# A change to a kernel

A Trainium2 kernel in raw Bass. Each change is traced through the code before it is run; then its result is given, and at the end why.

## The inputs

The reference program's inputs, by name, type and shape:

~~~text
x: float32 [8, 1024, 128]
adj: float32 [8, 1024, 1024]
L0_gnn_W1: float32 [5, 128, 256]
L0_gnn_b1: float32 [5, 256]
L0_gnn_W2: float32 [5, 256, 128]
L0_gnn_b2: float32 [5, 128]
L0_gnn_fusion_w: float32 [5]
L1_gnn_epsilon: float32 []
L1_gnn_W1: float32 [128, 512]
L1_gnn_b1: float32 [512]
L1_gnn_rms_weight: float32 [512]
L1_gnn_W2: float32 [512, 128]
L1_gnn_b2: float32 [128]
L2_gnn_gamma: float32 [128]
L2_gnn_beta: float32 [128]
L2_gnn_W_self: float32 [128, 128]
L2_gnn_W_neigh: float32 [128, 128]
L3_gnn_W: float32 [128, 128]
L3_gnn_b: float32 [128]
~~~

## The kernel

This version passes the check below. Parts that the changes do not touch are left out, as marked.

~~~python
from contextlib import ExitStack
import numpy as np
import concourse.bass as bass
from concourse import mybir
B, N, D, HID = 8, 1024, 128, 512
P = 128
NB = N // P
HB = NB // 2
HALF = N // 2
KH = HID // P
G0, T0, S0 = 5, 2, 32
E0 = 256
N0 = 25
XS = 3
RS = 4
GROUPS = [list(range(25)), [0, 1, 2, 3, 4, 5, 6, 7, 8], [0, 9, 10, 11, 12, 13, 14], [6, 7, 8, 12, 13, 14],
          [3, 4, 5, 9, 10, 11]]
F32 = mybir.dt.float32
F32R = mybir.dt.float32r
ALU = mybir.AluOpType
ACT = mybir.ActivationFunctionType
AX = mybir.AxisListType
def cnt(graph, per_graph, c):
    return graph * per_graph + c
def need(eng, sem, value):
    if isinstance(value, int) and value <= 0:
        return
    eng.wait_ge(sem, value)
def build(nc, t_in, out):
    x_d, adjT_d = t_in["x"], t_in["adjT"]
    x0_d = nc.dram_tensor("x_layer0", (T0, P, D), F32).ap()
    with ExitStack() as ctx:
        def sb(name, shape, dt=F32, where=ctx):
            return where.enter_context(nc.sbuf_tensor(name, shape, dt))
        def sem(name):
            return ctx.enter_context(nc.semaphore(name))
        def bank(name):
            return ctx.enter_context(nc.psum_tensor(name, [P, HALF], F32))
        acc12 = [bank("acc12_0"), bank("acc12_1")]
        acc3 = [bank("acc3_0"), bank("acc3_1")]
        hid = [bank("hid_0"), bank("hid_1")]
        turn = bank("turn")
        mlp = bank("mlp")
        p1_bank = [turn, mlp]
        X = sb("X", [P, XS * N])
# ... lines 46 to 48 left out
        aggH, aggL = v2H, v2L = sb("v2H", [P, N], F32R), sb("v2L", [P, N], F32R)
# ... lines 50 to 72 left out
        stat6 = sb("stat6", [P, HB, 6])
        ln = ["ln1", "ln2a", "ln2b", "ln3"]
        def small(name, *shape):
            return {k: [sb(f"{name}_{k}_{g}", [P, *shape]) for g in range(2)] for k in ln}
# ... lines 77 to 84 left out
        rrms = sb("rrms", [P, 2])
        deg = sb("deg", [P, 16])
        dnz = sb("dnz", [P, 16])
        dz = sb("dz", [P, 16])
# ... lines 89 to 92 left out
        def sb0(name, shape, dt=F32):
            return sb(name, shape, dt, early)
# ... lines 95 to 144 left out
        sc_kept = sem("scales_kept")
        rs_mm, deg_steps, deg_pow = sem("rs_mm"), sem("deg_steps"), sem("deg_pow")
        ln_steps = {k: sem(k + "_steps") for k in ln}
        pow_done = {k: sem(k + "_pow") for k in ln}
        ln_rstd = {k: sem(k + "_rstd") for k in ln}
        relu_done = {k: sem(k + "_relu") for k in ("ln1", "ln2a")}
        h3_done = [sem("h3_done_0"), sem("h3_done_1")]
        vH = {k: sem(f"v{k}_hi") for k in (1, 2, 3)}
# ... lines 153 to 163 left out
        xnT_mm, xnT_copied, p1_mm, p1_copied, p2_mm = (sem(s) for s in ("xnT_mm", "xnT_copied", "p1_mm", "p1_copied", "p2_mm"))
        z_done, xz_done, sp_steps, x2_done = sem("z_done"), sem("x_relu_z"), sem("softplus_steps"), sem("x2_done")
        hT_mm, hT_copied, t3_mm, v3_steps = sem("hT_mm"), sem("hT_copied"), sem("t3_mm"), sem("v3_steps")
        oT_mm, o_scaled, x3_done = sem("oT_mm"), sem("o_scaled"), sem("x3_done")
        stored = [sem("stored_0"), sem("stored_1")]
        def xcols(graph, k0, k):
            return X[:, bass.ds((graph % XS) * N + k0 * D, k * D)]
        def tile_cols(graph, j, c0, c):
            return bass.ds(((graph + 1) % 2) * (NB * N) + j * N + c0, c)
        def blk(ap, k):
            return ap[:, k * D:(k + 1) * D]
        def by_block(ap):
            return ap.rearrange("p (k d) -> p k d", d=D)
        def over_blocks(ap, k=HB):
            return ap[:, :].unsqueeze(1).broadcast_to([P, k, D])
# ... lines 179 to 208 left out
            def load_x(c):
                sp.dma_start(by_block(xcols(c, 0, NB)),
                             x_d[bass.ds(c, 1)].rearrange("a (k p) d -> p (a k) d", p=P)).then_inc(xm_in, 16)
            def load_x0(c):
                sp.wait_ge(xm_in, cnt(c, 16, 16))
                sp.dma_start(xcols(c, 0, 1)[0:N0, :],
                             x0_d.rearrange("t (b n) d -> (t b) n d", n=S0)[bass.ds(c, 1), 0:N0, :]
                             .rearrange("a n d -> (a n) d")).then_inc(x0_in, 16)
            def load_tiles(c, j0, j1):
                for j in range(j0, j1):
                    if j >= RS:
                        sp.wait_ge(lo_ready, cnt(c, NB, (j - RS) // 2 * 2 + 2))
                    elif j == 0 and (not isinstance(c, int) or c):
                        sp.wait_ge(lo_ready, cnt(c - 1, NB, NB))
                        sp.wait_ge(summed, cnt(c - 1, 2 * (NB - 1), 2 * (NB - 1)))
                    sp.dma_start(raw[:, j % RS, :],
                                 adjT_d[bass.ds(c, 1), j * P:(j + 1) * P, :].rearrange("a p n -> p (a n)")
                                 ).then_inc(raw_in[j % RS], 16)
            def store(p):
                for g in range(2):
                    sp.wait_ge(x3_done, cnt(p, 2, g + 1))
                    sp.dma_start(out[bass.ds(p, 1), g * HALF:(g + 1) * HALF, :].rearrange("a (k p) d -> p (a k) d", p=P),
                                 by_block(xcols(p, g * HB, HB))).then_inc(stored[g], 16)
# ... lines 232 to 243 left out
        def _(pe):
            mm = nc.tensor.matmul
            def layer0():
# ... lines 247 to 251 left out
                for tt in range(T0):
                    pe.wait_ge(s0_dve, 8 + tt)
                    m = ma[:, tt, :, :].rearrange("p g n -> p (g n)")
                    mm(acc3[tt][:, :], h0[:, tt, :], m[:, 0:HALF], start=True, stop=True)
                    mm(hid[tt][:, 0:P], h0[:, tt, :], m[:, HALF:], start=True, stop=True).then_inc(s0_pe, 1)
                pe.wait_ge(l0_w, 16)
# ... lines 258 to 288 left out
            def a1_start(j):
                pe.wait_ge(lo_ready, j + 1)
                a_tile(0, acc12, 1, v1H, v1L, j, False)
            def split_mm(dst, sH, sL, mH, mL, start, stop):
                mm(dst, sH, mH, start=start, stop=False)
                mm(dst, sH, mL, start=False, stop=False)
                return mm(dst, sL, mH, start=False, stop=stop)
            def a_tile(graph, acc, which, H, L, j, last_stop):
                first = 1 if which == 1 and isinstance(graph, int) and graph == 0 else 0
                if j == HB or j == first:
                    pe.wait_ge(vH[which], cnt(graph, 2, j // HB + 1))
                    pe.wait_ge(vL[which], cnt(graph, 2, j // HB + 1))
                for g in range(2):
                    last = split_mm(acc[g][:, :], blk(H, j), blk(L, j), adjH[:, tile_cols(graph, j, g * HALF, HALF)],
                                    adjL[:, tile_cols(graph, j, g * HALF, HALF)], j == first, last_stop and j == NB - 1)
                    if last_stop and j == NB - 1 and which == 2:
                        last.then_inc(a2_mm, 1)
                return last
# ... lines 307 to 332 left out
            def phase_q(b, p):
                for s in range(NB + 3):
                    if b is not None and s < NB:
                        if s % HB == 0:
                            pe.wait_ge(agg_lo, cnt(b, 2, s // HB + 1))
                        if s >= 2:
                            pe.wait_ge(weighted, cnt(b, NB, s - 1))
                            pe.wait_ge(squared, cnt(b, NB, s - 1))
                        elif p is not None:
                            pe.wait_ge(z_done, cnt(p, 2, s + 1))
                        split_mm(hid[s % 2][:, :], blk(aggH, s), blk(aggL, s), w1H[:, :], w1L[:, :], True, False)
                        mm(hid[s % 2][:, :], onesR[:, :], b1R[:, :], start=False, stop=True).then_inc(w1_mm, 1)
                    if p is not None and s in (1, 4):
                        layer3_turn(b, p, s // 4)
                    if b is not None and s in (1, 2):
                        if s == 1:
                            pe.wait_ge(summed, cnt(b, 2 * (NB - 1), 2 * (NB - 1)))
                        for k in range((s - 1) * HB, s * HB):
                            last = mm(acc3[1][:, k:k + 1], blk(rowsum, k), ones[:, :], start=True, stop=True)
                        last.then_inc(rs_mm, 1)
                    if p is not None and s in (3, 5):
                        layer3_transform(b, p, s // 2 - 1)
                    if p is not None and b is not None and s >= NB:
                        a3_tiles(p, s - NB, s - NB + 1)
                    if b is not None and 2 <= s <= NB + 1:
                        k = s - 2
                        pe.wait_ge(silu_done, cnt(b, NB, k + 1))
                        if k >= 1:
                            pe.wait_ge(sT_copied, cnt(b, NB, k))
                        elif p is not None:
                            pe.wait_ge(p1_copied, cnt(p, 2, 1))
                        for h in range(KH):
                            last = nc.tensor.transpose(blk(turn, h), blk(u[k % 2], h), ident[:, :])
                        last.then_inc(turn_mm, 1)
                    if b is not None and s >= 3:
                        k = s - 3
                        pe.wait_ge(sT_copied, cnt(b, NB, k + 1))
                        if k >= 1:
                            pe.wait_ge(x1_done, cnt(b, NB, k))
                        elif p is not None:
                            pe.wait_ge(p1_copied, cnt(p, 2, 2))
                        for h in range(KH):
                            last = mm(mlp[:, 0:D], blk(sT, h), blk(w2, h), start=(h == 0), stop=(h == KH - 1))
                        last.then_inc(w2_mm, 1)
            def a3_tiles(p, j0, j1):
                for j in range(j0, j1):
                    if j == 0:
                        pe.wait_ge(v3_steps, cnt(p, 4, 4))
                    a_tile(p, acc3, 3, v3H, v3L, j, True).then_inc(a3_tile, 1)
            def a3_by_halves(p):
                for g in range(2):
                    for j in range(NB):
# ... lines 385 to 387 left out
                        cols = tile_cols(p, j, g * HALF, HALF)
                        last = split_mm(acc3[g][:, :], blk(v3H, j), blk(v3L, j), adjH[:, cols], adjL[:, cols],
                                        j == 0, j == NB - 1)
                        if g == 1 and j == 1:
# ... lines 392 to 394 left out
            def output_turn(p, g):
                pe.wait_ge(o_copied if g == 0 else o_copied2, cnt(p, 1, 1))
                for k in range(HB):
                    last = nc.tensor.transpose(blk(acc3[g], k), blk(colT, g * HB + k), ident[:, :])
                last.then_inc(oT_mm, 1)
            def layer3_turn(b, p, g):
                pe.wait_ge(h3_done[g], cnt(p, 1, 1))
                if g == 0:
                    if b is None:
                        pe.wait_ge(o_scaled, cnt(p - 1, 2, 2))
                else:
                    pe.wait_ge(hT_copied, cnt(p, 2, g))
                for k in range(HB):
                    last = nc.tensor.transpose(blk(acc3[0], k), blk(t[g], k), ident[:, :])
                last.then_inc(hT_mm, 1)
            def layer3_transform(b, p, g):
                pe.wait_ge(hT_copied, cnt(p, 2, g + 1))
                if g == 1:
                    pe.wait_ge(v3_steps, cnt(p, 4, 1))
                elif b is not None:
                    pe.wait_ge(deg_steps, cnt(b, 4, 1))
                else:
                    pe.wait_ge(p1_copied, cnt(p, 2, 2))
                for k in range(HB):
                    last = mm(blk(acc3[1] if b is not None else mlp, k), blk(fT, k), w3[:, :], start=True, stop=True)
                last.then_inc(t3_mm, 1)
            def xn_turn(b, g):
                pe.wait_ge(xn_steps, cnt(b, 4, 2 * g + 2))
                pe.wait_ge(weighted, cnt(b, NB, NB - 1 + g))
                pe.wait_ge(squared, cnt(b, NB, NB - 1 + g))
                for k in range(HB):
                    last = nc.tensor.transpose(blk(hid[g], k), blk(xn, k), ident[:, :])
                last.then_inc(xnT_mm, 1)
            def xn_self(b, g):
                pe.wait_ge(xnT_copied, cnt(b, 2, g + 1))
                if g == 0:
                    pe.wait_ge(sT_copied, cnt(b, NB, NB))
                else:
                    pe.wait_ge(x1_done, cnt(b, NB, NB))
                for k in range(HB):
                    last = mm(blk(p1_bank[g], k), blk(fT, k), wsum[:, :], start=True, stop=True)
                last.then_inc(p1_mm, 1)
# ... lines 437 to 467 left out
        def _(act):
# ... lines 469 to 475 left out
            def split_hi(c, j):
                act.wait_ge(raw_in[j % RS], cnt(c, 16 * (NB // RS), 16 * (j // RS + 1)))
                if j < NB - 2 and (not isinstance(c, int) or c >= 2):
                    act.wait_ge(a3_tile, cnt(c - 2, NB, j + 1))
                if j == 0 and (not isinstance(c, int) or c >= 1):
                    act.wait_ge(deg_steps, cnt(c - 1, 4, 3))
                a(adjH[:, tile_cols(c, j, 0, N)], raw[:, j % RS, :], ACT.Copy,
                  accum_out=deg[:, NB + j:NB + j + 1]).then_inc(hi_ready, 1)
            def layer0():
                split_hi(0, 0)
# ... lines 486 to 490 left out
                for tt in range(T0):
                    act.wait_ge(s0_pe, 2 + tt)
                    a(gt1[:, tt, 0:HALF], acc3[tt][:, :], ACT.Copy)
                    a(gt1[:, tt, HALF:], hid[tt][:, 0:P], ACT.Copy).then_inc(gt1_copied, 1)
                    split_hi(0, 2 + tt)
                for s in range(G0 + 2):
# ... lines 497 to 504 left out
                    if s >= 2:
                        r = s - 2
                        act.wait_ge(out_scaled, r + 1)
                        a(o0[:, 1, :], o0[:, 0, :], ACT.Relu, scale=cw[:, r:r + 1]).then_inc(out_weighted, 1)
                    if s < 2:
                        relu("ln1", 0, s)
                        v_hi(1, v1H, 0, s, relu_done["ln1"], s + 1)
                    if 2 <= s < 2 + NB - RS:
                        split_hi(0, RS + s - 2)
            def first_block():
                act.wait_ge(first_rstd, 1)
                a(blk(t1[0], 0), xcols(0, 0, 1), ACT.Relu, scale=rstd["ln1"][0][:, 0:1],
                  bias=shift["ln1"][0][:, 0:1]).then_inc(first_relu, 1)
                act.wait_ge(first_relu, 1)
                a(v1H[:, 0:D], blk(t1[0], 0), ACT.Copy).then_inc(first_hi, 1)
            def relu(kind, graph, g):
                act.wait_ge(ln_rstd[kind], cnt(graph, 2, g + 1))
                dst = t1[g] if kind == "ln1" else t[g]
                for k in range(HB):
                    last = a(blk(dst, k), xcols(graph, g * HB + k, 1), ACT.Relu, scale=rstd[kind][g][:, k:k + 1],
                             bias=shift[kind][g][:, k:k + 1])
                last.then_inc(relu_done[kind], 1)
            def v_hi(which, H, graph, g, ready, value):
                act.wait_ge(ready, value)
                a(H[:, g * HALF:(g + 1) * HALF], (t1 if which == 1 else t)[g][:, :], ACT.Copy).then_inc(vH[which], 1)
            def phase_p(b, p):
                if p is not None:
                    act.wait_ge(nb_copied2, cnt(p, 1, 1))
                    for g in range(2):
                        act.wait_ge(p1_mm, cnt(p, 2, g + 1))
                        a(z[g][:, :], p1_bank[g][:, :], ACT.Copy).then_inc(p1_copied, 1)
                    a(warm[:, :], ones[:, :], ACT.Exp)
                    if b is not None:
                        for j in range(NB - 2, NB):
                            split_hi(b, j)
                    for g in range(2):
                        act.wait_ge(z_done, cnt(p, 2, g + 1))
                        a(t[g][:, :], z[g][:, :], ACT.Abs).then_inc(sp_steps, 1)
                    for g in range(2):
                        act.wait_ge(sp_steps, cnt(p, 6, 1 + g))
                        a(t[g][:, :], t[g][:, :], ACT.Exp, scale=-1.0).then_inc(sp_steps, 1)
                    for g in range(2):
                        act.wait_ge(sp_steps, cnt(p, 6, 3 + g))
                        a(t[g][:, :], t[g][:, :], ACT.Ln, bias=1.0).then_inc(sp_steps, 1)
                if b is not None:
                    a(warm[:, :], ones[:, :], ACT.Silu)
                    agg_hi_part(b, 0)
                if p is not None:
                    act.wait_ge(ln_steps["ln3"], cnt(p, 6, 3))
                    for k in range(HB):
                        last = a(blk(t[0], k), xcols(p, k, 1), ACT.Relu, bias=negmean["ln3"][0][:, k:k + 1])
                    last.then_inc(h3_done[0], 1)
            def agg_hi_part(b, g):
                act.wait_ge(a1_mm, cnt(b, 2, g + 1))
                a(aggH[:, g * HALF:(g + 1) * HALF], acc12[g][:, :], ACT.Copy).then_inc(agg_hi, 1)
            def phase_q(b, p, c):
                for s in range(NB + 2):
                    if b is not None and s < NB:
                        act.wait_ge(w1_mm, cnt(b, NB, s + 1))
                        if s >= 2:
                            act.wait_ge(msq, cnt(b, NB, s - 1))
                        if not isinstance(b, int) or b or s:
                            act.wait_ge(squared, cnt(b, NB, s))
                        a(junk[:, :], hid[s % 2][:, :], ACT.Square, scale=HID ** -0.5,
                          accum_out=ss[:, s % 2:s % 2 + 1]).then_inc(squared, 1)
                        if s == 1:
                            agg_hi_part(b, 1)
                    if p is not None and s in (1, 4):
                        turn3_copy(p, s // 4)
                    if b is not None and 1 <= s <= NB:
                        k = s - 1
                        act.wait_ge(rms, cnt(b, NB, k + 1))
                        act.wait_ge(weighted, cnt(b, NB, k + 1))
                        a(u[k % 2][:, :], u[k % 2][:, :], ACT.Silu, scale=rrms[:, k % 2:k % 2 + 1]).then_inc(silu_done, 1)
                    if b is not None and 2 <= s <= NB + 1:
                        k = s - 2
                        act.wait_ge(turn_mm, cnt(b, NB, k + 1))
                        if k >= 1:
                            act.wait_ge(w2_mm, cnt(b, NB, k))
                        a(sT[:, :], turn[:, :], ACT.Copy).then_inc(sT_copied, 1)
                    if b is not None and s == NB:
                        relu("ln2a", b, 0)
            def turn3_copy(p, g):
                act.wait_ge(hT_mm, cnt(p, 2, g + 1))
                if g == 1:
                    act.wait_ge(t3_mm, cnt(p, 2, 1))
                else:
                    act.wait_ge(p1_mm, cnt(p, 2, 2))
                a(fT[:, :], acc3[0][:, :], ACT.Copy).then_inc(hT_copied, 1)
            def phase_r(b, p, c):
                if c is not None:
                    for j in range(3):
                        split_hi(c, j)
                if b is not None:
                    v_hi(2, v2H, b, 0, v2_scaled, cnt(b, 2, 1))
                    relu("ln2a", b, 1)
                if c is not None:
                    split_hi(c, 3)
                if p is not None:
                    act.wait_ge(a3_tile, cnt(p, NB, NB if b is not None else 1))
                    a(colT[:, 0:HALF], acc3[0][:, :], ACT.Copy).then_inc(o_copied, 1)
                if b is not None:
                    act.wait_ge(xnT_mm, cnt(b, 2, 1))
                    if p is not None:
                        act.wait_ge(t3_mm, cnt(p, 2, 2))
                    a(fT[:, :], hid[0][:, :], ACT.Copy).then_inc(xnT_copied, 1)
                if b is not None:
                    v_hi(2, v2H, b, 1, v2_scaled, cnt(b, 2, 2))
                if c is not None:
                    for j in range(4, NB - 2):
                        split_hi(c, j)
                    for g in range(2):
                        relu("ln1", c, g)
                    for g in range(2):
                        v_hi(1, v1H, c, g, relu_done["ln1"], cnt(c, 2, g + 1))
                if b is not None:
                    act.wait_ge(xnT_mm, cnt(b, 2, 2))
                    act.wait_ge(p1_mm, cnt(b, 2, 1))
                    a(fT[:, :], hid[1][:, :], ACT.Copy).then_inc(xnT_copied, 1)
                    act.wait_ge(a2_mm, cnt(b, 2, 1))
                    if p is not None:
                        act.wait_ge(oT_mm, cnt(p, 2, 2))
                    a(colT[:, 0:HALF], acc12[0][:, :], ACT.Copy).then_inc(nb_copied, 1)
            layer0()
            first_block()
            phase_p(0, None)
            phase_q(0, None, 1)
            phase_r(0, None, 1)
            with act.Fori(1, B - 1) as i:
                phase_p(i, i - 1)
                phase_q(i, i - 1, i + 1)
                phase_r(i, i - 1, i + 1)
            phase_p(B - 1, B - 2)
            phase_q(B - 1, B - 2, None)
            phase_r(B - 1, B - 2, None)
            phase_p(None, B - 1)
            phase_q(None, B - 1, None)
            phase_r(None, B - 1, None)
        @block.vector
        def _(dve):
            v = nc.vector
            def setup():
                v.memset(ones[:, :], 1.0)
                v.memset(rms_eps[:, :], 1e-6)
                v.memset(power[:, :], -0.5).then_inc(const_ready, 1)
            def layer0():
                dve.wait_ge(l0_in, 16 * 3)
                i2 = ident[:, :].unsqueeze(1).broadcast_to([P, T0, P])
                v.tensor_tensor(adj0, adj0, i2, ALU.add).then_inc(s0_dve, 1)
                for tt in range(T0):
                    last = v.bn_stats(st0[:, tt, :], xr[:, tt, :])
                last.then_inc(s0_dve, 1)
                v.tensor_reduce(fmx[:, 0:1], fus[:, :], AX.X, ALU.max).then_inc(s0_dve, 1)
                dve.wait_ge(s0_dve, 3)
                for tt in range(T0):
                    v.bn_aggr(mv0[:, tt, :], st0[:, tt, :])
                v.tensor_scalar(fmx[:, 1:2], fmx[:, 0:1], -1.0, None, ALU.mult).then_inc(s0_dve, 1)
                dve.wait_ge(s0_dve, 4)
                v.tensor_scalar(ve0[:, :], mv0[:, :, 1], 1e-5, None, ALU.add).then_inc(s0_dve, 1)
                dve.wait_ge(s0_pe, 1)
                v.tensor_tensor(dg0[:, 0, :].rearrange("p (t g) -> p t g", g=G0),
                                acc12[0][:, 0:T0 * G0].rearrange("p (t g) -> p t g", g=G0),
                                member.unsqueeze(1).broadcast_to([P, T0, G0]), ALU.mult).then_inc(s0_own, 1)
                dve.wait_ge(s0_own, 1)
                v.tensor_scalar(dg0[:, 1, :], dg0[:, 0, :], 0.0, None, ALU.not_equal)
                v.tensor_scalar(dg0[:, 2, :], dg0[:, 0, :], 0.0, None, ALU.is_equal).then_inc(s0_own, 1)
                dve.wait_ge(s0_own, 2)
                v.tensor_tensor(dg0[:, 2, :], dg0[:, 2, :], dg0[:, 0, :], ALU.add).then_inc(s0_dve, 1)
                dve.wait_ge(s0_pool, 1)
                for tt in range(T0):
                    last = v.tensor_scalar(h0[:, tt, :], xr[:, tt, :], mv0[:, tt, 0:1], rs0[:, tt:tt + 1],
                                           ALU.subtract, ALU.mult)
                last.then_inc(s0_dve, 1)
                dve.wait_ge(s0_pool, 2)
                v.tensor_tensor(di0[:, :], dg0[:, 3, :], dg0[:, 1, :], ALU.mult).then_inc(s0_own, 1)
                dve.wait_ge(s0_own, 3)
                for tt in range(T0):
                    v.tensor_tensor(ma[:, tt, :, :], adj0[:, tt, :].unsqueeze(1).broadcast_to([P, G0, P]),
                                    di0[:, tt * G0:(tt + 1) * G0].unsqueeze(2).broadcast_to([P, G0, P]), ALU.mult
                                    ).then_inc(s0_dve, 1)
                dve.wait_ge(s0_act, 1)
                v.reciprocal(fsum[:, 1:2], fsum[:, 0:1]).then_inc(s0_own, 1)
                dve.wait_ge(s0_own, 4)
                v.scalar_tensor_tensor(cw[:, :], fex[:, :], fsum[:, 1:2], member, ALU.mult, ALU.mult
                                       ).then_inc(s0_dve, 1)
                dve.wait_ge(xm_in, 16)
                for g in range(2):
                    stats("ln1", 0, g, xsrc(0, g))
                split_lo(0, 0)
                dve.wait_ge(l0_b, 16)
                for s in range(G0 + 2):
                    if s < G0:
                        dve.wait_ge(c1_mm, s + 1)
                        need(dve, g2_mm, s - 1)
                        for tt in range(T0):
                            q = tt * G0 + s
                            cols = slice(tt * E0, (tt + 1) * E0)
                            last = v.scalar_tensor_tensor(h10[:, s % 2, cols], hid[s % 2][:, cols], di0[:, q:q + 1],
                                                          b10[:, s * E0:(s + 1) * E0], ALU.mult, ALU.add)
                        last.then_inc(c1_scaled, 1)
                    if s >= 2:
                        r = s - 2
                        dve.wait_ge(out_mm, r + 1)
                        need(dve, out_weighted, r)
                        for tt in range(T0):
                            q = tt * G0 + r
                            last = v.scalar_tensor_tensor(o0[:, 0, tt * D:(tt + 1) * D], blk(mlp, tt), di0[:, q:q + 1],
                                                          b20[:, r * D:(r + 1) * D], ALU.mult, ALU.add)
                        last.then_inc(out_scaled, 1)
                    if s < RS - 1:
                        split_lo(0, s + 1)
                    if s in (3, 4):
                        v_lo(1, v1H, v1L, 0, s - 3)
                    if s >= 5:
                        weights(s - 3)
                    if s >= 2:
                        dve.wait_ge(out_weighted, r + 1)
                        v.tensor_tensor(in0[:, 0:T0 * D], in0[:, 0:T0 * D], o0[:, 1, :], ALU.add).then_inc(x0_added, 1)
                        if 3 <= s < G0 + 1:
                            split_lo(0, RS + s - 3)
                        dve.wait_ge(x0_added, r + 1)
            def first_block():
                v.tensor_copy(xcols(0, 0, 1)[0:N0, :], xr[0:N0, 0, :]).then_inc(x0_in, 16)
                dve.wait_ge(x0_in, 16)
                v.bn_stats(stat6[:, 0, :], xcols(0, 0, 1)).then_inc(first_steps, 1)
                dve.wait_ge(first_steps, 1)
                v.bn_aggr(mv["ln1"][0][:, 0, :], stat6[:, 0, :]).then_inc(first_steps, 1)
                dve.wait_ge(first_steps, 2)
                v.tensor_scalar(negmean["ln1"][0][:, 0:1], mv["ln1"][0][:, 0, 0:1], -1.0, None, ALU.mult)
                v.tensor_scalar(veps["ln1"][0][:, 0:1], mv["ln1"][0][:, 0, 1:2], 1e-5, None, ALU.add
                                ).then_inc(first_steps, 1)
                split_lo(0, NB - 1)
                weights(4)
                weights(5)
                dve.wait_ge(first_hi, 1)
                v.tensor_tensor(v1L[:, 0:D], blk(t1[0], 0), v1H[:, 0:D].bitcast(F32), ALU.subtract).then_inc(first_lo, 1)
            def weights(step):
                if step == 2:
                    dve.wait_ge(w_in, 16 * 5)
                    v.tensor_tensor(wsum[:, :], wself[:, :], wneigh, ALU.add)
                    v.tensor_copy(w1H[:, :], w1[:, :])
                    v.tensor_scalar(epsI[:, :], ident[:, :], eps[:, 0:1], None, ALU.mult)
                    v.tensor_copy(b1hi[:, :], b1r2[:, :])
                    v.tensor_copy(onesR[:, :], ones[0:2, :].broadcast_to([2, P])).then_inc(const_ready, 1)
                    return
                dve.wait_ge(const_ready, step - 1)
                if step == 3:
                    v.tensor_copy(epsH[:, :], epsI[:, :])
                    v.tensor_tensor(w1L[:, :], w1[:, :], w1H[:, :].bitcast(F32), ALU.subtract).then_inc(const_ready, 1)
                elif step == 4:
                    v.tensor_tensor(b1lo[:, :], b1r2[:, :], b1hi[:, :].bitcast(F32), ALU.subtract)
                    v.tensor_tensor(epsL[:, :], epsI[:, :], epsH[:, :].bitcast(F32), ALU.subtract).then_inc(const_ready, 1)
                elif step == 5:
                    v.tensor_scalar(b1lo[:, :], b1lo[:, :], ident[0:2, 1:2], None, ALU.mult).then_inc(const_ready, 1)
                elif step == 6:
                    v.scalar_tensor_tensor(b1R[:, :], b1hi[:, :].bitcast(F32), ident[0:2, 0:1], b1lo[:, :],
                                           ALU.mult, ALU.add).then_inc(const_ready, 1)
            def split_lo(c, j):
                dve.wait_ge(hi_ready, cnt(c, NB, j + 1))
                if j < RS and j % 2:
                    dve.wait_ge(summed, cnt(c, 2 * (NB - 1), 2 * j))
                cols = tile_cols(c, j, 0, N)
                v.tensor_tensor(adjL[:, cols], raw[:, j % RS, :], adjH[:, cols].bitcast(F32), ALU.subtract
                                ).then_inc(lo_ready, 1)
            def stats(kind, graph, g, source):
                steps = ln_steps[kind]
                v.tensor_copy(tick[:, 0:1], power[:, 0:1])
                for k in range(HB):
                    last = v.bn_stats(stat6[:, k, :], source(k))
                last.then_inc(steps, 1)
                dve.wait_ge(steps, cnt(graph, 6, 3 * g + 1))
                v.tensor_copy(tick[:, 1:2], power[:, 0:1])
                for k in range(HB):
                    last = v.bn_aggr(mv[kind][g][:, k, :], stat6[:, k, :])
                last.then_inc(steps, 1)
                dve.wait_ge(steps, cnt(graph, 6, 3 * g + 2))
                v.tensor_scalar(negmean[kind][g][:, :], mv[kind][g][:, :, 0], -1.0, None, ALU.mult)
                v.tensor_scalar(veps[kind][g][:, :], mv[kind][g][:, :, 1], 1e-5, None, ALU.add).then_inc(steps, 1)
            def v_lo(which, H, L, graph, g):
                dve.wait_ge(vH[which], cnt(graph, 2, g + 1))
                cols = slice(g * HALF, (g + 1) * HALF)
                v.tensor_tensor(L[:, cols], (t1 if which == 1 else t)[g][:, :], H[:, cols].bitcast(F32), ALU.subtract).then_inc(vL[which], 1)
            def xsrc(graph, g):
                return lambda k: xcols(graph, g * HB + k, 1)
            def tsrc(g):
                return lambda k: blk(t[g], k)
            def degrees(b):
                dve.wait_ge(rs_mm, cnt(b, 2, 2))
                v.tensor_copy(deg[:, 0:NB], acc3[1][:, 0:NB]).then_inc(deg_steps, 1)
                dve.wait_ge(deg_steps, cnt(b, 4, 1))
                dve.wait_ge(hi_ready, cnt(b, NB, NB))
                v.tensor_scalar(dz[:, :], deg[:, :], 0.0, None, ALU.is_equal)
                v.tensor_scalar(dnz[:, 0:NB], deg[:, 0:NB], 0.0, None, ALU.not_equal)
                v.tensor_scalar(dnz[:, NB:], deg[:, NB:], 0.0, -1.0, ALU.not_equal, ALU.mult).then_inc(deg_steps, 1)
                dve.wait_ge(deg_steps, cnt(b, 4, 2))
                v.tensor_tensor(dsafe[:, :], deg[:, :], dz[:, :], ALU.add).then_inc(deg_steps, 1)
            def agg_lo_part(b, g):
                dve.wait_ge(agg_hi, cnt(b, 2, g + 1))
                cols = slice(g * HALF, (g + 1) * HALF)
                v.tensor_tensor(aggL[:, cols], acc12[g][:, :], aggH[:, cols].bitcast(F32), ALU.subtract).then_inc(agg_lo, 1)
            def degrees_end(b):
                dve.wait_ge(deg_pow, cnt(b, 1, 1))
                v.tensor_tensor(sc_b[:, :], dpow[:, :], dnz[:, :], ALU.mult).then_inc(deg_steps, 1)
            def phase_p(b, p, c):
                if p is not None:
                    v.tensor_copy(sc_p[:, :], sc_b[:, :]).then_inc(sc_kept, 1)
                    dve.wait_ge(sc_kept, cnt(p, 1, 1))
                    for g in range(2):
                        dve.wait_ge(p1_copied, cnt(p, 2, g + 1))
                        dve.wait_ge(p2_mm, cnt(p, 2, g + 1))
                        for k in range(HB):
                            n = g * HB + k
                            last = v.scalar_tensor_tensor(blk(z[g], k), blk(hid[g], k), sc_p[:, NB + n:NB + n + 1],
                                                          blk(z[g], k), ALU.mult, ALU.add)
                        last.then_inc(z_done, 1)
                        dve.wait_ge(z_done, cnt(p, 2, g + 1))
                        v.scalar_tensor_tensor(xcols(p, g * HB, HB), z[g][:, :], 0.0, xcols(p, g * HB, HB),
                                               ALU.max, ALU.add).then_inc(xz_done, 1)
                    if b is not None:
                        for j in range(NB - 2, NB):
                            split_lo(b, j)
                if c is not None:
                    for g in range(2):
                        stats_1(c, g)
                if p is not None:
                    for g in range(2):
                        if b is not None and g == 1:
                            agg_lo_part(b, 0)
                        dve.wait_ge(sp_steps, cnt(p, 6, 5 + g))
                        v.tensor_tensor(xcols(p, g * HB, HB), xcols(p, g * HB, HB), t[g][:, :], ALU.add
                                        ).then_inc(x2_done, 1)
                        dve.wait_ge(x2_done, cnt(p, 2, g + 1))
                        stats("ln3", p, g, xsrc(p, g))
                elif b is not None:
                    agg_lo_part(b, 0)
            def phase_q(b, p, c):
                for s in range(NB + 3):
                    if b is not None and s < NB:
                        dve.wait_ge(w1_mm, cnt(b, NB, s + 1))
                        if s >= 2:
                            dve.wait_ge(turn_mm, cnt(b, NB, s - 1))
                        dve.wait_ge(squared, cnt(b, NB, s + 1))
                        v.tensor_tensor(u[s % 2][:, :], hid[s % 2][:, :], wrms[:, :], ALU.mult).then_inc(weighted, 1)
                        if s == 1:
                            agg_lo_part(b, 1)
                    if b is not None and s == 2:
                        degrees(b)
                    if b is not None and s >= 3:
                        k = s - 3
                        dve.wait_ge(w2_mm, cnt(b, NB, k + 1))
                        if k == 0:
                            dve.wait_ge(xb2, cnt(b, 1, 1))
                        v.tensor_tensor(xcols(b, k, 1), xcols(b, k, 1), mlp[:, 0:D], ALU.add).then_inc(x1_done, 1)
                    if p is not None and s == 2:
                        for k in range(HB):
                            last = v.tensor_scalar(blk(t[1], k), xcols(p, HB + k, 1), mv["ln3"][1][:, k, 0:1], 0.0,
                                                   ALU.subtract, ALU.max)
                        last.then_inc(h3_done[1], 1)
                    if p is not None and s in (3, 5):
                        g = s // 2 - 1
                        dve.wait_ge(pow_done["ln3"], cnt(p, 2, g + 1))
                        dve.wait_ge(t3_mm, cnt(p, 2, g + 1))
                        for k in range(HB):
                            bank3 = acc3[1] if b is not None else mlp
                            last = v.scalar_tensor_tensor(blk(t[g], k), blk(bank3, k), rstd["ln3"][g][:, k:k + 1],
                                                          b3bc, ALU.mult, ALU.add)
                        last.then_inc(v3_steps, 1)
                        dve.wait_ge(v3_steps, cnt(p, 4, 2 * g + 1))
                        for k in range(HB):
                            n = g * HB + k
                            last = v.tensor_scalar(blk(t[g], k), blk(t[g], k), sc_p[:, n:n + 1], None, ALU.mult)
                        last.then_inc(v3_steps, 1)
                    if p is not None and s in (4, 6):
                        g = s // 2 - 2
                        dve.wait_ge(v3_steps, cnt(p, 4, 2 * g + 2))
                        v.tensor_copy(v3H[:, g * HALF:(g + 1) * HALF], t[g][:, :]).then_inc(vH[3], 1)
                        v_lo(3, v3H, v3L, p, s // 2 - 2)
                    if b is not None and s == HB + 3:
                        dve.wait_ge(x1_done, cnt(b, NB, HB))
                        stats("ln2a", b, 0, xsrc(b, 0))
                    if b is not None and s == NB + 1:
                        xn_norm(b, 0)
            def xn_norm(b, g):
                dve.wait_ge(relu_done["ln2a"], cnt(b, 2, g + 1))
                stats("ln2b", b, g, tsrc(g))
                for k in range(HB):
                    last = v.scalar_tensor_tensor(blk(t[g], k), blk(t[g], k), mv["ln2b"][g][:, k, 0:1], gam[:, :],
                                                  ALU.subtract, ALU.mult)
                last.then_inc(xn_steps, 1)
            def xn_end(b, g):
                dve.wait_ge(pow_done["ln2b"], cnt(b, 2, g + 1))
                dve.wait_ge(xn_steps, cnt(b, 4, 2 * g + 1))
                if g == 1:
                    dve.wait_ge(xnT_mm, cnt(b, 2, 1))
                    dve.wait_ge(v2_scaled, cnt(b, 2, 1))
                for k in range(HB):
                    last = v.scalar_tensor_tensor(blk(xn, k), blk(t[g], k), rstd["ln2b"][g][:, k:k + 1], bet[:, :],
                                                  ALU.mult, ALU.add)
                last.then_inc(xn_steps, 1)
            def xn_scale(b, g):
                dve.wait_ge(xn_steps, cnt(b, 4, 2 * g + 2))
                for k in range(HB):
                    n = g * HB + k
                    last = v.tensor_scalar(blk(t[g], k), blk(xn, k), sc_b[:, n:n + 1], None, ALU.mult)
                last.then_inc(v2_scaled, 1)
            def output(b, p, g):
                dve.wait_ge(oT_mm, cnt(p, 2, g + 1))
                if b is not None:
                    dve.wait_ge(turn_mm, cnt(b, NB, NB))
                s_in = sc_p[:, g * HB:(g + 1) * HB].unsqueeze(2).broadcast_to([P, HB, D])
                v.scalar_tensor_tensor(by_block(z[g][:, :]), by_block(acc3[g][:, :]), 0.0, s_in,
                                       ALU.max, ALU.mult).then_inc(o_scaled, 1)
                dve.wait_ge(o_scaled, cnt(p, 2, g + 1))
                v.tensor_tensor(xcols(p, g * HB, HB), xcols(p, g * HB, HB), z[g][:, :], ALU.add
                                ).then_inc(x3_done, 1)
            def phase_r(b, p, c):
                if b is not None:
                    degrees_end(b)
                    xn_end(b, 0)
                    xn_scale(b, 0)
                    dve.wait_ge(x1_done, cnt(b, NB, NB))
                    stats("ln2a", b, 1, xsrc(b, 1))
                if b is not None:
                    v_lo(2, v2H, v2L, b, 0)
                if c is not None:
                    split_lo(c, 0)
                    split_lo(c, 1)
                if b is not None:
                    xn_norm(b, 1)
                if b is None:
                    output(b, p, 0)
                if p is not None:
                    dve.wait_ge(a3_tile, cnt(p, NB, NB if b is not None else 2))
                    v.tensor_copy(colT[:, HALF:], acc3[1][:, :]).then_inc(o_copied2, 1)
                if b is not None:
                    xn_end(b, 1)
                    xn_scale(b, 1)
                if c is not None:
                    split_lo(c, 2)
                if b is not None:
                    v_lo(2, v2H, v2L, b, 1)
                if c is not None:
                    split_lo(c, 3)
                if p is not None and b is not None:
                    output(b, p, 0)
                if c is not None:
                    split_lo(c, 4)
                if p is not None:
                    output(b, p, 1)
                if c is not None:
                    split_lo(c, 5)
                    v_lo(1, v1H, v1L, c, 0)
                if b is not None:
                    dve.wait_ge(a2_mm, cnt(b, 2, 2))
                    if p is not None:
                        dve.wait_ge(oT_mm, cnt(p, 2, 2))
                    v.tensor_copy(colT[:, HALF:], acc12[1][:, :]).then_inc(nb_copied2, 1)
                if c is not None:
                    v_lo(1, v1H, v1L, c, 1)
            def stats_1(c, g):
                if g == 0:
                    dve.wait_ge(x0_in, cnt(c, 16, 16))
                stats("ln1", c, g, xsrc(c, g))
            setup()
            layer0()
            first_block()
            weights(6)
            phase_p(0, None, 1)
            phase_q(0, None, 1)
            phase_r(0, None, 1)
            with dve.Fori(1, B - 1) as i:
                phase_p(i, i - 1, i + 1)
                phase_q(i, i - 1, i + 1)
                phase_r(i, i - 1, i + 1)
            phase_p(B - 1, B - 2, None)
            phase_q(B - 1, B - 2, None)
            phase_r(B - 1, B - 2, None)
            phase_p(None, B - 1, None)
            phase_q(None, B - 1, None)
            phase_r(None, B - 1, None)
        @block.gpsimd
        def _(pool):
            gp = nc.gpsimd
            def pw(dst, src, n):
                return gp.tensor_tensor(dst, src, power[:, 0:n], ALU.pow)
            def add_rows(c, j):
                for h in range(2):
                    add_half(c, j, h)
            def add_half(c, j, h):
                cols = slice(h * HALF, (h + 1) * HALF)
                if h == 0:
                    pool.wait_ge(raw_in[j % RS], cnt(c, 16 * (NB // RS), 16 * (j // RS + 1)))
                if j == 1:
                    if h == 0:
                        pool.wait_ge(raw_in[0], cnt(c, 16 * (NB // RS), 16))
                        if not isinstance(c, int) or c >= 1:
                            pool.wait_ge(rs_mm, cnt(c - 1, 2, 2))
                    first = raw[:, 0, cols]
                else:
                    pool.wait_ge(summed, cnt(c, 2 * (NB - 1), 2 * (j - 2) + h + 1))
                    first = rowsum[:, cols]
                gp.tensor_tensor(rowsum[:, cols], first, raw[:, j % RS, cols], ALU.add).then_inc(summed, 1)
            def rstd_of(kind, graph, g):
                pool.wait_ge(ln_steps[kind], cnt(graph, 6, 3 * g + 3))
                pw(rstd[kind][g][:, :], veps[kind][g][:, :], HB).then_inc(pow_done[kind], 1)
                if kind in ("ln2b", "ln3"):
                    return
                pool.wait_ge(pow_done[kind], cnt(graph, 2, g + 1))
                gp.tensor_tensor(shift[kind][g][:, :], negmean[kind][g][:, :], rstd[kind][g][:, :], ALU.mult
                                 ).then_inc(ln_rstd[kind], 1)
            def phase_p(b, p, c):
                if b is not None and p is not None:
                    for j in range(NB - 2, NB):
                        add_rows(b, j)
                if c is not None:
                    rstd_of("ln1", c, 0)
                    rstd_of("ln1", c, 1)
                if p is not None:
                    rstd_of("ln3", p, 0)
                    if b is None:
                        rstd_of("ln3", p, 1)
            def phase_q(b, p, c):
                for s in range(NB):
                    if b is not None:
                        pool.wait_ge(squared, cnt(b, NB, s + 1))
                        if s >= 2:
                            pool.wait_ge(silu_done, cnt(b, NB, s - 1))
                        e = s % 2
                        gp.tensor_tensor(sse[:, e:e + 1], ss[:, e:e + 1], rms_eps[:, :], ALU.add).then_inc(msq, 1)
                        pool.wait_ge(msq, cnt(b, NB, s + 1))
                        pw(rrms[:, e:e + 1], sse[:, e:e + 1], 1).then_inc(rms, 1)
                    if b is not None and p is not None and s == 0:
                        rstd_of("ln3", p, 1)
                    if c is not None and 2 <= s:
                        add_half(c, s // 2, s % 2)
                if b is not None:
                    rstd_of("ln2a", b, 0)
                    pool.wait_ge(deg_steps, cnt(b, 4, 3))
                    pw(dpow[:, :], dsafe[:, :], 2 * NB).then_inc(deg_pow, 1)
            def phase_r(b, p, c):
                if b is not None:
                    rstd_of("ln2b", b, 0)
                    rstd_of("ln2a", b, 1)
                    rstd_of("ln2b", b, 1)
                if c is not None:
                    for j in range(RS, NB - 2):
                        add_rows(c, j)
                    plus_b2(c)
            def plus_b2(c):
                pool.wait_ge(relu_done["ln1"], cnt(c, 2, 2))
                gp.tensor_tensor(by_block(xcols(c, 0, NB)), by_block(xcols(c, 0, NB)), over_blocks(b2bc, NB), ALU.add
                                 ).then_inc(xb2, 1)
# ... lines 1057 to 1085 left out
def kernel(**inputs):
    import concourse.bacc as bacc
    from concourse.bass_utils import run_bass_kernel_spmd as run
    def laid(a):
        return np.ascontiguousarray(a)
# ... lines 1091 to 1117 left out
    t_in = {k[3:]: nc.dram_tensor(k, a.shape, F32, kind="ExternalInput").ap() for k, a in arrays.items()}
    out = nc.dram_tensor("out", x.shape, F32, kind="ExternalOutput").ap()
# ... lines 1120 to 1122 left out
~~~

## The check

Each version is built for the chip and then run in the instruction-level simulator with its race detector on. The run must end, and the outputs must be finite and agree with the reference within bounds. A version can fail by a data race, a semaphore race, a deadlock, NaN or inf, wrong values, a read of memory that it has not written, or a refusal by the build. The simulator fills memory that was never written with NaN and refuses most reads of bytes that still belong to an earlier tile.

## Change 1, to the kernel above

~~~diff
--- before.py
+++ after.py
@@ -597,9 +597,10 @@
                         split_hi(c, j)
                 if b is not None:
                     v_hi(2, v2H, b, 0, v2_scaled, cnt(b, 2, 1))
-                    relu("ln2a", b, 1)
                 if c is not None:
                     split_hi(c, 3)
+                if b is not None:
+                    relu("ln2a", b, 1)
                 if p is not None:
                     act.wait_ge(a3_tile, cnt(p, NB, NB if b is not None else 1))
                     a(colT[:, 0:HALF], acc3[0][:, :], ACT.Copy).then_inc(o_copied, 1)
@@ -789,8 +790,6 @@
             def tsrc(g):
                 return lambda k: blk(t[g], k)
             def degrees(b):
-                dve.wait_ge(rs_mm, cnt(b, 2, 2))
-                v.tensor_copy(deg[:, 0:NB], acc3[1][:, 0:NB]).then_inc(deg_steps, 1)
                 dve.wait_ge(deg_steps, cnt(b, 4, 1))
                 dve.wait_ge(hi_ready, cnt(b, NB, NB))
                 v.tensor_scalar(dz[:, :], deg[:, :], 0.0, None, ALU.is_equal)
@@ -817,6 +816,7 @@
                             last = v.scalar_tensor_tensor(blk(z[g], k), blk(hid[g], k), sc_p[:, NB + n:NB + n + 1],
                                                           blk(z[g], k), ALU.mult, ALU.add)
                         last.then_inc(z_done, 1)
+                    for g in range(2):
                         dve.wait_ge(z_done, cnt(p, 2, g + 1))
                         v.scalar_tensor_tensor(xcols(p, g * HB, HB), z[g][:, :], 0.0, xcols(p, g * HB, HB),
                                                ALU.max, ALU.add).then_inc(xz_done, 1)
@@ -839,6 +839,9 @@
                     agg_lo_part(b, 0)
             def phase_q(b, p, c):
                 for s in range(NB + 3):
+                    if b is not None and s == 2:
+                        dve.wait_ge(rs_mm, cnt(b, 2, 2))
+                        v.tensor_copy(deg[:, 0:NB], acc3[1][:, 0:NB]).then_inc(deg_steps, 1)
                     if b is not None and s < NB:
                         dve.wait_ge(w1_mm, cnt(b, NB, s + 1))
                         if s >= 2:
@@ -939,11 +942,10 @@
                 if b is not None:
                     xn_end(b, 1)
                     xn_scale(b, 1)
+                if b is not None:
+                    v_lo(2, v2H, v2L, b, 1)
                 if c is not None:
                     split_lo(c, 2)
-                if b is not None:
-                    v_lo(2, v2H, v2L, b, 1)
-                if c is not None:
                     split_lo(c, 3)
                 if p is not None and b is not None:
                     output(b, p, 0)
~~~

### Trace

1. The diff, in order.
 - ACT `phase_r`: `relu("ln2a", b, 1)` moves behind `split_hi(c, 3)`; touches t[1], relu_done, adjH, raw slot 3.
 - DVE `degrees`: the rs_mm wait and the copy acc3[1] to deg[:, 0:8] leave.
 - DVE `phase_p`: the z loop is cut in two, so both z_done increments precede both X updates.
 - DVE `phase_q`: the removed pair reappears at the head of s == 2.
 - DVE `phase_r`: `v_lo(2, v2H, v2L, b, 1)` moves ahead of `split_lo(c, 2)`.

2. ACT move: can `split_hi(c, 3)` need the relu that now follows it? It waits for raw_in[3] and, with c - 2 = p, for a3_tile 8p+4. DVE's route from that relu is `xn_norm(b, 1)`, then `xn_end(b, 1)`. Before `xn_end(b, 1)` DVE waits `a3_tile, cnt(p, NB, NB)`, so tile 4 of p could never have depended on xn_steps 4b+4. PE `phase_r` is left out, but the printed PE waits on xn_steps ask only for 2 or 4. The load of slot 3 waits, through j == 0, on graph b's lo_ready and summed, both finished earlier. The new position closes.

3. Degree copy: can DVE stall at s == 2 on something that needs its own weighted 8b+3? PE at s = 2 issues its w1 group after `weighted, cnt(b, NB, s - 1)` = 8b+1, then the row-sum matmuls with rs_mm 2b+2. DVE has given weighted 8b+2 by then, so there is no cycle. `degrees` still waits deg_steps 4b+1 before reading deg. PE overwrites acc3[1] in `layer3_transform(b, p, 0)` only after deg_steps 4b+1, so the bank is not shared in time.

4. `v_lo(2, ..., 1)`: it waits vH[2] 2b+2. ACT gives that after split_hi(c, 0..3), the relu, o_copied and xnT_copied. None of these needs `split_lo(c, 2)`: slots 0 to 3 load without graph c's lo_ready, and v2_scaled 2b+2 comes from `xn_scale(b, 1)` just before. No deadlock there.

5. The z loop, waits first. The g = 1 half needs p1_copied 2p+2 and p2_mm 2p+2 before X half 0 is updated. PE's p2 lines are left out; no printed line waits on xz_done. Reading z is safe: each X update waits z_done 2p+1 or 2p+2.

6. Who now orders the X update before the next reader of those bytes? That reader is `v.tensor_tensor(xcols(p, g * HB, HB), xcols(p, g * HB, HB), t[g][:, :], ALU.add`. Its only wait is `sp_steps, cnt(p, 6, 5 + g)`, from ACT, and that chain starts from z_done.
 Old order, g = 0: X update 0, z half 1, wait z_done 2p+2. A later DVE instruction's completion was awaited, covering X update 0. X update 1 was covered by the x2_done 2p+1 wait.
 New order: z half 0, z half 1 (z_done 2p+2), X update 0, X update 1. Both z_done waits can be met before X update 0 finishes, so they cover nothing after it.

7. Does some other wait cover it? In the Fori trips c is set, and `stats_1` waits ln_steps ln1, incremented by later DVE instructions; that closes those trips. In `phase_p(B - 1, B - 2, None)` there is no stats_1: two `split_lo` calls stand between, waiting only hi_ready (j = 6, 7, so no summed wait). Hi_ready comes from ACT, which does not wait for xz_done. In `phase_p(None, B - 1, None)` even those are absent: X update 0, X update 1, then the add on half 0 behind sp_steps 6*7+5 = 47. ACT reaches 47 from z_done alone.

8. Does engine order suffice? The Trainium skill's page "VectorE: DVE Perf Modes" says that the drain does not make a same-engine read-after-write safe and that a semaphore is treated as needed. It also measured one intervening DVE op as removing the stale read, so silicon might return right bytes here. The kernel itself gives each such pair a self-wait (x2_done, o_scaled, sc_kept, x0_added), and the xz_done increment has no printed waiter. The pair is therefore unordered by any semaphore. Half 1 remains covered by x2_done 2p+1, which follows X update 1 on DVE.

9. Weighing: the three other moves close. The uncovered X half 0 in the two tail calls is missing its ordering on every schedule, with values probably still right. The forecast is a data race on X between the X update and the softplus add, the remaining doubt being whether the detector accepts distance on one engine.

Verdict before the run: it fails with a data race (chance of passing: 21 in 100).

### Result

The version failed with a data race.

~~~text
RaceCondition: Single-core race (core 0)
READ(X) without proper synchronization with prior op WRITE(X) which is DVE instruction #1433, but this READ is only synchronized with DVE instructions through #1432.
Prior Instruction I-3361 : DVE TensorScalarPtr wait:S[z_done]>=13 out=[dt.float32@X_set:[[3072, 128], [1, 512]]] in=[dt.float32@u_0_set:[[512, 128], [1, 512]], 0, dt.float32@X_set:[[3072, 128], [1, 512]]] op0=AluOpType.max reverse0=False op1=AluOpType.add reverse1=False apply_transpose=False is_tensor_scalar_addr=False is_scalar_tensor_tensor=True is_tensor_tensor_scan=False negate_second_output=False  update:S[x_relu_z]++1
Current Instruction I-3369 : DVE TensorTensor wait:S[softplus_steps]>=41 out=[dt.float32@X_set:[[3072, 128], [1, 512]]] in=[dt.float32@X_set:[[3072, 128], [1, 512]], dt.float32@t_0_set:[[512, 128], [1, 512]]] op=AluOpType.add  update:S[x2_done]++1
~~~

## Why change 1 failed

Another version passed the same check. Against the failing version:

~~~diff
--- before.py
+++ after.py
@@ -830,6 +830,7 @@
                     for g in range(2):
                         if b is not None and g == 1:
                             agg_lo_part(b, 0)
+                        dve.wait_ge(xz_done, cnt(p, 2, g + 1))
                         dve.wait_ge(sp_steps, cnt(p, 6, 5 + g))
                         v.tensor_tensor(xcols(p, g * HB, HB), xcols(p, g * HB, HB), t[g][:, :], ALU.add
                                         ).then_inc(x2_done, 1)
~~~

The rule comes from the message: a DVE read of X must be synchronized past the earlier DVE write, and this one is "only synchronized with DVE instructions through #1432". `z_done>=13` is 2p+1 and `softplus_steps>=41` is 6p+5, so p = 6, g = 0: the call `phase_p(B - 1, B - 2, None)`.

The added `for g in range(2):` puts both z halves before both X updates. The half-0 X update is #1433. The last z_done wait (14) reaches only z half 1, issued before it, evidently #1432. The two `split_lo` calls wait on hi_ready from ACT, and the add waits on sp_steps, whose ACT chain starts from z_done. Nothing covers #1433.

In the passing kernel the half-0 update preceded z half 1, so the wait for z_done 2p+2 covered it. In the Fori trips `stats_1` covers it with ln_steps waits.

The added `dve.wait_ge(xz_done, cnt(p, 2, g + 1))` waits on the X update's own increment (13 here), a real cure.

On a chip, harm is unlikely: the skill page on VectorE measured one intervening DVE op as removing the stale read, and X update 1 and two `split_lo` ops intervene. That is a measurement on other pairs; this pair was not run there.

The trace in hindsight. Steps 6 and 7 decided it: both z_done waits can be met before X update 0 finishes, and the tail calls lack `stats_1`. The message confirms the half (g = 0) and the first of the two tail calls, p = 6; the second, with 6*7+5 = 47 for p = 7, is right by the code but was not reported. The result settles step 9's doubt: the checker does not accept distance on one engine. Step 2 noted that PE `phase_r` is left out, and step 5 that the p2 lines are; the finding rests on neither. The moves cleared in steps 2 to 4 remain in the passing version, which supports them for the simulator.

To carry over. When a loop of dependent DVE steps is split into two loops, check for each write which later self-wait on DVE had covered it, and repeat the check in the tail calls where optional work and its waits drop out.
